# A change to a kernel

A Trainium2 kernel in raw Bass. Each change is traced through the code before it is run; then its result is given, and at the end why.

## The inputs

From the reference program:

~~~python
kernel_name = 'mk_flamingo_gated_d2_seqx_r4_41f237'
~~~

The reference program's inputs, by name, type and shape:

~~~text
x: float32 [2, 1024, 256]
ctx_1024: float32 [2, 77, 256]
fside_BxSxS2_0: float32 [2, 1024, 77]
g_xattn: float32 [2]
g_ffn: float32 [2]
L0_xattn_w_q: float32 [256, 256]
L0_xattn_w_k: float32 [256, 256]
L0_xattn_w_v: float32 [256, 256]
L0_xattn_w_o: float32 [256, 256]
L0_ffn_w1: float32 [1024, 256]
L0_ffn_w2: float32 [256, 1024]
L1_xattn_Wq: float32 [256, 256]
L1_xattn_bq: float32 [256]
L1_xattn_Wk: float32 [256, 256]
L1_xattn_bk: float32 [256]
L1_xattn_Wv: float32 [256, 256]
L1_xattn_bv: float32 [256]
L1_xattn_Wo: float32 [256, 256]
L1_xattn_bo: float32 [256]
L1_xattn_distance_scaling: float32 []
L1_ffn_router_w: float32 [8, 256]
L1_ffn_router_b: float32 [8]
L1_ffn_w1: float32 [8, 256, 1024]
L1_ffn_b1: float32 [8, 1024]
L1_ffn_w2: float32 [8, 1024, 256]
L1_ffn_b2: float32 [8, 256]
L1_ffn_gamma: float32 [256]
L1_ffn_beta: float32 [256]
~~~

## The kernel

This version passes the check below. Parts that the changes do not touch are left out, as marked.

~~~python
import numpy as np
from contextlib import ExitStack
import concourse.bass as bass
from concourse import mybir
F32, F16 = mybir.dt.float32, mybir.dt.float16
ALU = mybir.AluOpType
ACT = mybir.ActivationFunctionType
AX = mybir.AxisListType
B, S, D, H, KEYS, HID = 2, 1024, 256, 16, 77, 1024
HD = D // H
N = B * S
NT = N // 128
UR = 256
NU = N // UR
UPB = NU // B
DK = D // 128
FK = HID // 128
HH = H // 2
TPH = 5
KR = -(-HH * KEYS // TPH)
# ... lines 21 to 25 left out
GH = 4
QB = 2 * HD
QM = 3 * QB
# ... lines 29 to 32 left out
SX = 16.0
# ... lines 34 to 44 left out
EPS = 1e-5
def build(nc, io):
    es = ExitStack()
    with es:
        def sb(name, shape, dt=F32):
# ... lines 50 to 55 left out
        ones32 = sb("ones32", [128, 128])
# ... lines 57 to 59 left out
        pmask = sb("pmask", [128, 2])
# ... lines 61 to 81 left out
        bq_c = sb("bq_c", [128, DK]); bk_c = sb("bk_c", [128, DK]); b1_c = sb("b1_c", [128, FK])
        bqs = sb("bqs", [128, DK]); bks = sb("bks", [128, DK]); b1s = sb("b1s", [128, FK])
        bv_r = sb("bv_r", [1, D])
        orow = sb("orow", [128, 2, D])
        NSC = 5
        bc = sb("bc", [128, NSC + 2 * D])
# ... lines 88 to 99 left out
        v32 = sb("v32", [KEYS, B, D])
# ... lines 101 to 103 left out
        ktb = sb("ktb", [128, DK * B, GH, 2 * KR], F16)
# ... lines 105 to 107 left out
        wsum = sb("wsum", [128, 2]); ws = sb("ws", [128, 2]); wrs = sb("wrs", [128, 2, 2])
# ... lines 109 to 130 left out
        psD2, psBE, psA = psum("psD", 2), psum("psBE", 2), psum("psA", 4)
        psD = [psD2[:, i, :] for i in range(2)]
        psQ, psV, psX = psA[:, 0, :], psA[:, 1:3, :], psA[:, 3, :]
        psG = psA[:, 2, :]
# ... lines 135 to 147 left out
        d_ctx = sem("d_ctx"); d_row = sem("d_row"); d_col = sem("d_col")
# ... lines 149 to 152 left out
        s_const = sem("s_const")
        s_gate = sem("s_gate"); s_gsc = sem("s_gsc")
        s_abs = sem("s_abs"); s_wsp = sem("s_wsp"); s_ws = sem("s_ws"); s_tw = sem("s_tw");
        s_spl = sem("s_spl")
        s_sph = sem("s_sph")
        s_kp = sem("s_kp"); s_ks = sem("s_ks"); s_k32 = sem("s_k32"); s_v32 = sem("s_v32"); s_vp = sem("s_vp"); s_v = sem("s_v")
        s_vop = sem("s_vop"); s_vo = sem("s_vo"); s_kt = sem("s_kt"); s_ktl = sem("s_ktl")
        d_ktb = sem("d_ktb"); d_bb = sem("d_bb"); d_q = [sem(f"d_q{i}") for i in range(NQ)]
        s_ln = sem("s_ln"); s_bt = sem("s_bt"); s_bm = sem("s_bm"); s_bias = sem("s_bias")
# ... lines 162 to 169 left out
        A = [Stage(f"a{l}", "pq pm pmT psc ppv poT pwo pxT qhi qlo mx mTc exp phi plo norm oTh oTl res fac app xn dq q1 xTh xTl")
             for l in (0, 1)]
        F = Stage("f0", "pm1 phT pm2 pxT gelu amax q1 hTc res xn xb xTh xTl")
        E = Stage("f1", "pm1 pm2 relu hlo y fac xgb xb out")
        L0 = Stage("l0", "fac xn pxT xTh xTl")
        C_ONES, C_ID, C_HMASK, C_KTB, C_SEL, C_VM, C_ID16, C_IDM = range(1, 9)
# ... lines 176 to 182 left out
        def _(sp):
            def load_x(u):
                sp.dma_start(xs[:, 2 * u:2 * u + 2, :],
                             io["x"][u * UR:(u + 1) * UR, :].rearrange("(t p) d -> p t d", p=128)).then_inc(d_x[u], 16)
            def load_w(l, ws_):
                for w in ws_:
                    sp.dma_start(wraw[l, w][:, :, :], io[f"w{w}{l}"].rearrange("(c p) n -> p c n", p=128)).then_inc(d_w[l, w], 16)
            def key_blocks():
                sp.wait_ge(A[0]["psc"], 5 * NU)
                sp.wait_ge(s_kt, 8)
# ... lines 193 to 199 left out
                sp.wait_ge(s_ktl, 2)
# ... lines 201 to 209 left out
            def query_blocks(l, u):
                a, i = A[l], u % NQ
                sp.wait_ge(a["qhi"], u + 1)
                if l == 1 and u == 0:
                    sp.wait_ge(A[0]["psc"], 5 * NU)
# ... lines 215 to 217 left out
                if l == 1:
                    v = bT[1][BLO:KEYS, u * UR:(u + 1) * UR]
                    sp.dma_start(qb[QL:QL + KEYS - BLO, i, :, :, :].rearrange("p c g r -> p (c g) r"),
                                 v.unsqueeze(1).to_broadcast([KEYS - BLO, GH * DK, UR])).then_inc(d_q[i], 16)
                sp.wait_ge(a["qlo"], u + 1)
                head_pairs(l, u, 1, q[1])
            def shift_rows(l, u):
                a, i = A[l], u % NQ
                sp.wait_ge(a["mTc"], u + 1)
                for r in (0, 1):
                    sp.dma_start(qb[QM + r:QM + r + 1, i, :, :, :].rearrange("p c g r -> p (c g) r"),
                                 mT[r:H:2, u % 2, :]).then_inc(d_q[i], 16)
            sp.dma_start(ctxT[:, :, :], io["ctxT"].rearrange("(c p) k -> p c k", p=128)).then_inc(d_ctx, 16)
# ... lines 231 to 235 left out
                load_x(u)
            sp.dma_start(distN[:, :, :], io["distN"].rearrange("(t p) k -> p t k", p=128)).then_inc(d_dist, 16)
            sp.dma_start(distT[:, :], io["distT"]).then_inc(d_dist, 16)
# ... lines 239 to 244 stand in the diff
            sp.dma_start(tw2_raw[:, :, :], io["tw2"].rearrange("(c p) n -> p c n", p=128)).then_inc(d_tw2, 16)
# ... lines 246 to 257 stand in the diff
            query_blocks(0, 3)
            load_w(1, "qo")
            shift_rows(0, 3)
# ... lines 261 to 263 left out
            sp.wait_ge(s_bias, 2)
            sp.dma_start(bb[KEYS:128, :], bT[1][0:BLO, :]).then_inc(d_bb, 16)
            key_blocks()
            for u in range(NU):
                query_blocks(1, u)
                if u == 1:
                    sp.wait_ge(F["phT"], 2 * NU)
                    sp.wait_ge(F["amax"], NU)
                    sp.dma_start(ew1_raw[:, :, :], io["ew1"][0].rearrange("(c p) n -> p c n", p=128)).then_inc(d_ew1, 16)
                    sp.dma_start(ew2_raw[:, :, :], io["ew2"][0].rearrange("(c p) n -> p c n", p=128)).then_inc(d_ew2, 16)
                shift_rows(1, u)
            for u in range(NU):
                sp.wait_ge(E["out"], u + 1)
                sp.dma_start(io["out"][u * UR:(u + 1) * UR, :].rearrange("(t p) d -> p t d", p=128),
                             y32[:, u % 2, :, :]).then_inc(d_out[u % 2], 16)
            for i in (0, 1):
                sp.wait_ge(d_out[i], 16 * NU // 2)
        @block.gpsimd
        def _(pool):
            def link(i):
                n_pool[0] += 1
                i.then_inc(c_pool, 1)
                pool.wait_ge(c_pool, n_pool[0])
            def diag(t, v):
                link(nc.gpsimd.memset(t[:, :], 0.0))
                nc.gpsimd.affine_select(out=t[:, :], in_=t[:, :], compare_op=ALU.not_equal, fill=v, base=0,
                                        pattern=[[-1, 128]], channel_multiplier=1).then_inc(s_const, 1)
# ... lines 291 to 310 left out
            def factors_act(n, scale, done):
                g = factors(n, scale)
                link(nc.gpsimd.tensor_tensor(g[:, 6, :], g[:, 5, :], mv[:, n % 4, :, 0], ALU.mult))
                nc.gpsimd.tensor_scalar(g[:, 7, :], g[:, 6, :], -1.0, None, ALU.mult).then_inc(done, 1)
# ... lines 315 to 334 left out
            nc.gpsimd.memset(ones32[:, :], 1.0).then_inc(s_const, 1)
            diag(id32, 1.0)
            link(nc.gpsimd.memset(hmask[:, :], 1.0))
            link(nc.gpsimd.affine_select(out=hmask[:, :], in_=hmask[:, :], compare_op=ALU.is_ge, fill=0.0, base=0,
                                         pattern=[[-HD, HH]], channel_multiplier=1))
            nc.gpsimd.affine_select(out=hmask[:, :], in_=hmask[:, :], compare_op=ALU.is_ge, fill=0.0, base=HD - 1,
                                    pattern=[[HD, HH]], channel_multiplier=-1).then_inc(s_const, 1)
            rsqrt(0)
            rsqrt(1)
            pool.wait_ge(s_bm, 1)
            for g in range(GH):
                at = g * (2 * KEYS - KR)
                v = ktb[:, 0, g, at:at + 2 * KEYS].rearrange("p (h k) -> p h k", h=2)
                link(nc.gpsimd.affine_select(out=v, in_=v, compare_op=ALU.not_equal, fill=-SM, base=-QM,
# ... lines 349 to 351 left out
            i.then_inc(s_const, 1)
            link(nc.gpsimd.memset(selb[:, :], 0.0))
            selv = selb[:, 0:HH * KEYS].rearrange("p (h k) -> p h k", h=HH)
            link(nc.gpsimd.affine_select(out=selv, in_=selv, compare_op=ALU.not_equal, fill=SM, base=0,
                                         pattern=[[0, HH], [-1, KEYS]], channel_multiplier=1))
            nc.gpsimd.affine_select(out=selv[:, :, 0:BLO], in_=selv[:, :, 0:BLO], compare_op=ALU.not_equal, fill=SM,
                                    base=-KEYS, pattern=[[0, HH], [-1, BLO]], channel_multiplier=1)
            nc.gpsimd.memset(kt[:, :, :, HH * KEYS:KC], 0.0)
# ... lines 360 to 365 stand in the diff
                at = KR * t - KEYS * VH0[t]
                link(nc.gpsimd.affine_select(out=v, in_=v, compare_op=ALU.is_ge, fill=0.0, base=at,
                                             pattern=[[-KEYS, SLOTS]], channel_multiplier=1))
                i = nc.gpsimd.affine_select(out=v, in_=v, compare_op=ALU.is_ge, fill=0.0, base=KEYS - 1 - at,
                                            pattern=[[KEYS, SLOTS]], channel_multiplier=-1)
                if t < TPH - 1:
# ... lines 372 to 379 stand in the diff
                    return
                n = 5 * u + r
# ... lines 382 to 385 left out
            def attn_slot(l, s):
                plo(l, s - 2, 2)
                if 0 <= s - 4 < NU:
                    factors_act((1 + 2 * l) * NU + s - 4, (1.0, SX)[l], A[l]["fac"])
# ... lines 390 to 399 stand in the diff
            for u in range(NU):
                if u == 0:
# ... lines 402 to 406 left out
                normalise(2 * NU + u, xn[:, u % 2, :, :], u, SX).then_inc(F["xn"], 1)
                nc.gpsimd.tensor_tensor(xs[:, 2 * u:2 * u + 2, :], xs[:, 2 * u:2 * u + 2, :],
                                        orow[:, 0:1, :].to_broadcast([128, 2, D]), ALU.add).then_inc(F["xb"], 1)
# ... lines 410 to 412 left out
            for u in range(NU):
# ... lines 414 to 419 left out
                nc.gpsimd.tensor_tensor(xnk[:, 2 * u:2 * u + 2, :], xnk[:, 2 * u:2 * u + 2, :],
                                        orow[:, 1:2, :].to_broadcast([128, 2, D]), ALU.add).then_inc(E["xb"], 1)
                factors_dve(4 * NU + u, E["fac"])
        @block.scalar
        def _(act):
            a_ = nc.scalar.activation
            def tables_k(l):
                act.wait_ge(s_kp, l + 1)
                ge(act, s_ks, l)
                for c in range(DK):
                    src = psQ[:, c * 256:c * 256 + B * KEYS]
                    if l == 0:
                        i = a_(k32[:, c, :], src, ACT.Copy, scale=SK)
                    else:
                        i = a_(k32[:, c, :], src, ACT.Identity, scale=SK, bias=bks[:, c:c + 1])
                i.then_inc(s_k32, 1)
# ... lines 436 to 442 stand in the diff
                a_(xT[0][:, :, u * UR:(u + 1) * UR], bank[:, :].rearrange("p (c r) -> p c r", c=DK),
                   ACT.Copy).then_inc(stage["xTh"], 1)
            act.wait_ge(s_const, C_ONES)
            a_(epsc[:, 0:1], epsc[:, 1:2], ACT.Copy)
            def key_blocks():
                act.wait_ge(s_const, C_KTB)
                act.wait_ge(s_kt, 4)
                for g in range(GH):
                    rows = slice(g * QB, (g + 1) * QB)
                    cols = slice(g * 2 * KEYS, (g + 1) * 2 * KEYS)
                    at = slice(g * (2 * KEYS - KR), g * (2 * KEYS - KR) + 2 * KEYS)
                    for p in (0, 1):
                        act.dma_start(ktb[p * QB:(p + 1) * QB, :, g, at],
                                      kt[rows, :, :, cols].rearrange("p c b k -> p (c b) k")).then_inc(d_ktb, 16)
            def key_blocks_low():
                act.wait_ge(s_ktl, 1)
                for g in range(GH):
                    rows = slice(g * QB, (g + 1) * QB)
                    at = slice(g * (2 * KEYS - KR), g * (2 * KEYS - KR) + 2 * KEYS)
                    act.dma_start(ktb[2 * QB:QM, :, g, at],
                                  kml[rows, :, :, :].rearrange("p c b k -> p (c b) k")).then_inc(d_ktb, 16)
            def weights_hi(l, w):
                act.wait_ge(d_w[l, w], 16)
                a_(whl[l, w][0][:, :, :], wraw[l, w][:, :, :], ACT.Copy, scale=SW).then_inc(s_sph, 1)
            def ln0_applied(u):
                act.wait_ge(L0["fac"], u - 1)
                ge(act, L0["pxT"], u - 1)
                for j in (0, 1):
# ... lines 471 to 487 stand in the diff
                    a_(t, t, ACT.Ln, bias=b_).then_inc(s_ln, 1)
# ... lines 489 to 496 stand in the diff
                t = slice(r // 3 * NT // 2, (r // 3 + 1) * NT // 2)
                c = slice(r // 3 * N // 2, (r // 3 + 1) * N // 2)
                if s == 5 and r in (1, 4):
                    act.wait_ge(s_ln, 2)
                    act.wait_ge(s_gsc, 3)
                    a_(bN[:, t, :], distN[:, t, :], ACT.Copy, scale=dcol[:, 0:1])
                if s == 6 and r in (1, 4):
                    a_(bT[0][:, c], distT[:, c], ACT.Copy, scale=dcol[0:KEYS, 0:1]).then_inc(s_bt, 1)
                if s in (4, 5) and r == 3:
                    weights_hi(1, "qo"[s - 4])
            def expert_weights(s, r):
# ... lines 508 to 511 left out
                n = w[0].shape[1] // 2
                i = r // 3
                a_(w[0][:, i * n:(i + 1) * n, :], raw[:, i * n:(i + 1) * n, :], ACT.Copy, scale=SW).then_inc(s_sph, 1)
            def queries_hi(l, u):
# ... lines 516 to 523 left out
                i.then_inc(a["qhi"], 1)
            def outputs_hi(l, u):
# ... lines 526 to 528 left out
                a_(oT[0][:, u % 2, :, :], psX[:, :].rearrange("p (c r) -> p c r", c=DK), ACT.Copy).then_inc(a["oTh"], 1)
            def normalised(l, u):
                a = A[l]
                act.wait_ge(a["fac"], u + 1)
                if l == 0:
                    if u == 0:
                        act.wait_ge(L0["pxT"], NU)
# ... lines 536 to 564 left out
            def high(l, u, r):
                a, n = A[l], 5 * u + r
                if 0 <= u < NU:
                    act.wait_ge(a["exp"], n + 1)
                    ge(act, a["ppv"], 2 * (u - 1))
                    a_(ph[:, u % 2, 2 * r:2 * r + 2, :], p32[:, n % 4, :, :], ACT.Copy).then_inc(a["phi"], 1)
# ... lines 571 to 608 left out
            def ternary_first(s):
# ... lines 610 to 613 left out
                if u < NU:
                    for j in (0, 1):
# ... lines 616 to 621 left out
                        a_(h32[:, j, :], hps(n), ACT.Gelu, scale=dq1[:, n:n + 1]).then_inc(f["gelu"], 1)
                u = s - 1
                if 0 <= u < NU:
                    for j in (0, 1):
                        act.wait_ge(f["phT"], 2 * u + j + 1)
                        ge(act, f["pm2"], u - 1)
                        a_(hqT[:, u % 2, j, :, :], hTps(j), ACT.Identity, bias=epsc[:, 5:6]).then_inc(f["hTc"], 1)
            def ternary_second(s):
# ... lines 630 to 639 left out
                if 0 <= u < NU:
                    xT_hi(f, u, psX)
# ... lines 642 to 644 left out
            def expert_hidden(u, steps=range(4)):
# ... lines 646 to 650 left out
                for r in steps:
# ... lines 652 to 654 left out
                    for i2 in (0, 1):
                        c = 2 * r + i2
                        i = a_(ehT[0][:, u % 2, c, :], eps_(n)[:, i2 * UR:(i2 + 1) * UR], ACT.Relu,
                               scale=1.0 / SW, bias=b1s[:, c:c + 1])
                        i = a_(eh32[:, n % 4, i2, :], eps_(n)[:, i2 * UR:(i2 + 1) * UR], ACT.Relu,
                               scale=1.0 / SW, bias=b1s[:, c:c + 1])
# ... lines 661 to 672 stand in the diff
            for s in range(4, NU + 1):
                ternary_slot(s)
            queries_hi(1, 0)
# ... lines 676 to 691 left out
        def _(dve):
            v = nc.vector
            def link(i):
                n_dve[0] += 1
                i.then_inc(c_dve, 1)
                dve.wait_ge(c_dve, n_dve[0])
            def stats(n, src, eps=EPS):
# ... lines 699 to 703 left out
                link(i)
                v.tensor_scalar(lns[:, n % 4, 0, :], mv[:, n % 4, :, 1], eps, None, ALU.add).then_inc(s_var, 1)
            def refine(n, scale):
                g = lns[:, n % 4, :, :]
                dve.wait_ge(s_rs, n + 1)
                link(v.tensor_tensor(g[:, 2, :], g[:, 1, :], g[:, 1, :], ALU.mult))
                link(v.tensor_tensor(g[:, 3, :], g[:, 0, :], g[:, 2, :], ALU.mult))
                link(v.tensor_scalar(g[:, 4, :], g[:, 3, :], -0.5 * scale, 1.5 * scale, ALU.mult, ALU.add))
                link(v.tensor_tensor(g[:, 5, :], g[:, 4, :], g[:, 1, :], ALU.mult))
                return g[:, 5, :]
# ... lines 714 to 718 left out
            def xT_lo(stage, u, bank=psX):
                dve.wait_ge(stage["xTh"], u + 1)
                v.tensor_tensor(xT[1][:, :, u * UR:(u + 1) * UR], bank[:, :].rearrange("p (c r) -> p c r", c=DK),
                                xT[0][:, :, u * UR:(u + 1) * UR], ALU.subtract).then_inc(stage["xTl"], 1)
            def split_keys(l):
                dve.wait_ge(s_k32, l + 1)
                ge(dve, s_ktl, l)
# ... lines 726 to 732 stand in the diff
                                ksp[0][:, c:c + 1, b * KEYS:(b + 1) * KEYS].to_broadcast([128, HH, KEYS]),
                                hmask[:, :].unsqueeze(2).to_broadcast([128, HH, KEYS]), ALU.mult).then_inc(s_kt, 1)
            def tables_v(l, step):
                if step == 0:
                    dve.wait_ge(s_v32, l + 1)
                    ge(dve, s_vop, 4 * l)
                    link(v.tensor_copy(vsp[0][:, :, 0:D], v32[:, :, :]))
                    v.tensor_tensor(vsp[1][:, :, 0:D], v32[:, :, :], vsp[0][:, :, 0:D], ALU.subtract).then_inc(s_v, 1)
                    return
                b, hf = divmod(step - 1, 2)
                dve.wait_ge(s_vop, 4 * l + step)
                for p in (0, 1):
                    src = (psG, psX)[l][0:KR, p * 240:(p + 1) * 240].rearrange("p (t s d) -> p t s d", t=TPH, s=SLOTS)
                    i = v.tensor_tensor((vo, vlo)[p][:, b, hf, :, :, 0:HD], src,
                                        vm[:, :, :].unsqueeze(3).to_broadcast([KR, TPH, SLOTS, HD]), ALU.mult)
                i.then_inc(s_vo, 1)
                v.tensor_scalar(vo[:, b, hf, :, :, HD], vm[:, :, :], SM * SONE, None, ALU.mult).then_inc(s_vo, 1)
            def ln0_stats(u):
                dve.wait_ge(d_x[u], 16)
                stats(u, xs[:, 2 * u:2 * u + 2, :])
            def ln0_apply(u, r):
                ge(dve, L0["pxT"], u - 1)
                apply(u, xn[:, u % 2, :, :], xs[:, 2 * u:2 * u + 2, :], r).then_inc(L0["xn"], 1)
            def split_low(k, raw, hl):
                dve.wait_ge(s_sph, k)
                v.scalar_tensor_tensor(hl[1][:, :, :], raw[:, :, :], SW, hl[0][:, :, :],
                                       ALU.mult, ALU.subtract).then_inc(s_spl, 1)
            v.memset(ktb[:, :, :, :].rearrange("p n g k -> p (n g k)").bitcast(F32), 0.0).then_inc(s_bm, 1)
# ... lines 761 to 787 stand in the diff
                    dve.wait_ge(d_row, 16 * 7)
                    dve.wait_ge(d_col, 16 * 4)
                    v.tensor_scalar(gsc[:, :], gate[:, :], 1.0 / SY, None, ALU.mult)
                    v.tensor_scalar(bqs[:, :], bq_c[:, :], SY, None, ALU.mult)
                    v.tensor_scalar(bks[:, :], bk_c[:, :], SK, None, ALU.mult)
                    v.tensor_scalar(b1s[:, :], b1_c[:, :], SX, None, ALU.mult)
                    link(v.tensor_scalar(dcol[:, :], bc[:, 4:5], -1.0, None, ALU.mult))
                    link(v.tensor_tensor(dcol[:, :], dcol[:, :], bc[:, 4:5], ALU.max))
                    v.tensor_scalar(dcol[:, :], dcol[:, :], -SX, None, ALU.mult).then_inc(s_gsc, 1)
# ... lines 797 to 799 left out
                if r == 5:
                    v.tensor_scalar(orow[:, 0, :], orow[:, 0, :], gate[:, 1:2], None, ALU.mult)
# ... lines 802 to 808 stand in the diff
                raw, w = [t[:, :, :].rearrange("p c n -> p (c n)")[:, i * 512:(i + 1) * 512]
                          for t in ((tw1_raw, tw1), (tw2_raw, tw2))[k]]
                dve.wait_ge(s_abs, 2)
                link(v.tensor_scalar(w, raw, wrs[:, 1, k:k + 1], None, ALU.is_lt))
                v.scalar_tensor_tensor(w, raw, wrs[:, 0, k:k + 1], w, ALU.is_gt, ALU.subtract).then_inc(s_tw, 1)
# ... lines 814 to 818 left out
            def expert_weights_low(k, i):
                raw, w = ((ew1_raw, ew1), (ew2_raw, ew2))[k]
                c = slice(i * w[0].shape[1] // 2, (i + 1) * w[0].shape[1] // 2)
# ... lines 822 to 824 left out
            def quantise(l, u):
                a = A[l]
                dve.wait_ge(a["app"], u + 1)
                link(v.tensor_reduce(am[:, 0, :], xn[:, u % 2, :, :], AX.X, ALU.max, apply_absolute_value=True))
                link(v.tensor_scalar(am[:, 1, :], am[:, 0, :], EPS, 1.0 / 127.0, ALU.max, ALU.mult))
                ge(dve, a["q1"], u)
# ... lines 831 to 838 stand in the diff
                if s in (7, 8):
                    bias_low(s - 7)
                if s in (8, 9):
                    split_low(s - 5, wraw[1, "qo"[s - 8]], whl[1, "qo"[s - 8]])
                if s in (9, 10):
                    ternary_round(1, 2 * (s - 9))
                    ternary_round(1, 2 * (s - 9) + 1)
            def residual(l, u, ln):
# ... lines 847 to 851 left out
                v.scalar_tensor_tensor(x_u, psX[:, :].rearrange("p (j d) -> p j d", j=2), gsc[:, l:l + 1], x_u,
# ... lines 853 to 855 left out
            def queries_lo(l, u):
                a = A[l]
                dve.wait_ge(a["qhi"], u + 1)
                if l == 0:
                    i = v.tensor_tensor(q[1][:, u % 2, :, :].rearrange("p c r -> p (c r)"), psQ[:, :],
                                        q[0][:, u % 2, :, :].rearrange("p c r -> p (c r)"), ALU.subtract)
                for c in range(DK):
                    if l == 1:
                        i = v.scalar_tensor_tensor(q[1][:, u % 2, c, :], psQ[:, c * UR:(c + 1) * UR], bqs[:, c:c + 1],
                                                   q[0][:, u % 2, c, :], ALU.add, ALU.subtract)
                i.then_inc(a["qlo"], 1)
            def divide(l, u):
# ... lines 868 to 872 left out
                v.tensor_tensor(o32[:, u % 2, :, :].rearrange("p j (h d) -> p j h d", h=H), banks[:, :, :, 0:HD],
                                rec[:, :, :].unsqueeze(3).to_broadcast([128, 2, H, HD]), ALU.mult).then_inc(a["norm"], 1)
            def attn_slot(l, s, ln):
                a = A[l]
                for r in range(6):
                    j, k = divmod(r, 3)
                    if s < NU:
# ... lines 880 to 884 left out
                        v.tensor_reduce(mx[:, s % 2, j * H + 6 * k:j * H + 6 * k + hn],
                                        psBE[:, n % 2, 0:hn * KEYS].rearrange("p (h k) -> p h k", h=hn),
# ... lines 887 to 889 left out
                    if r == 1 and l == 1 and 0 <= s - 5 < NU:
                        xT_lo(a, s - 5, itb(l, s - 5))
                    if r == 5 and s + 1 < NU:
                        queries_lo(l, s + 1)
                    u = s - 3
                    if r == 3 and 0 <= u < NU:
                        dve.wait_ge(a["oTh"], u + 1)
                        v.tensor_tensor(oT[1][:, u % 2, :, :], psX[:, :].rearrange("p (c r) -> p c r", c=DK),
                                        oT[0][:, u % 2, :, :], ALU.subtract).then_inc(a["oTl"], 1)
                    if r == 4 and l == 0 and 0 <= s - 4 < NU:
                        quantise(l, s - 4)
                    if r == 3 and l == 0 and s > NU:
# ... lines 902 to 908 stand in the diff
                    if l == 0 and s == 1 and 1 <= r < 5:
# ... lines 910 to 916 stand in the diff
                    residual(l, s - 3, ln)
                if l == 0:
                    later_ends(s)
            def ternary_first(s):
                f = F
                u = s
                if u < NU:
# ... lines 924 to 928 left out
                    link(i)
                    link(v.tensor_scalar(g[:, 1, :], g[:, 0, :], EPS, 1.0 / 127.0, ALU.max, ALU.mult))
                    ge(dve, f["q1"], 2 * u)
                    v.reciprocal(g[:, 2, :], g[:, 1, :]).then_inc(f["amax"], 1)
                    v.tensor_scalar(dq2[:, 2 * u:2 * u + 2], g[:, 1, :], ws[:, 1:2], gate[:, 2:3], ALU.mult, ALU.mult)
                if 4 <= s < 8:
                    if s == 4:
                        dve.wait_ge(A[0]["ppv"], 2 * NU)
                    tables_v(1, s - 3)
# ... lines 938 to 965 left out
            def expert_sum(u):
# ... lines 967 to 971 left out
                v.scalar_tensor_tensor(y, xnk[:, 2 * u:2 * u + 2, :], SY / SX, acc_(u)[:, :].rearrange("p (j d) -> p j d", j=2),
                                       ALU.mult, ALU.add).then_inc(e["y"], 1)
                dve.wait_ge(e["y"], u + 1)
                stats(4 * NU + u, y, EPS * SY * SY)
            def expert_norm(u):
# ... lines 977 to 979 left out
                dve.wait_ge(e["fac"], u + 1)
                for j in (0, 1):
                    i = v.scalar_tensor_tensor(y[:, j, :], y[:, j, :], mv[:, n % 4, j, 0:1], gg[:, :], ALU.subtract, ALU.mult)
                link(i)
                dve.wait_ge(e["xgb"], u + 1)
                for j in (0, 1):
# ... lines 986 to 998 stand in the diff
                ternary_second(s)
                if s == 2:
                    split_keys(1)
                if s == 3:
                    tables_v(1, 0)
# ... lines 1004 to 1008 left out
            queries_lo(1, 0)
# ... lines 1010 to 1036 left out
        def _(pe):
            mm, tr = nc.tensor.matmul, nc.tensor.transpose
            def x_transposes(src, done, bank=psX):
# ... lines 1040 to 1043 left out
            def tables_k(l):
                pe.wait_ge(d_ctx, 16)
                pe.wait_ge(d_w[l, "k"], 16)
                if l == 1:
                    pe.wait_ge(A[0]["qlo"], NU)
                    pe.wait_ge(A[0]["xTh"], NU - 5)
                for c in range(DK):
                    for k in range(DK):
                        i = mm(psQ[:, c * 256:c * 256 + B * KEYS], wraw[l, "k"][:, k, c * 128:(c + 1) * 128],
                               ctxT[:, k, :], start=(c == 0 and k == 0), stop=(c == k == DK - 1))
                i.then_inc(s_kp, 1)
            def tables_v(l):
                pe.wait_ge(d_w[l, "v"], 16)
                if l == 1:
                    pe.wait_ge(d_col, 16 * 4)
# ... lines 1059 to 1065 stand in the diff
                    if l == 1:
                        i = mm(o, ones32[0:1, 0:KEYS], bv_r[:, :], start=False, stop=(b == 1))
                i.then_inc(s_vp, 1)
            def tables_vo(l, k):
                b, hf = divmod(k, 2)
                if k == 0:
                    pe.wait_ge(s_v, l + 1)
                else:
                    pe.wait_ge(s_vo, 8 * l + 2 * k - 1)
# ... lines 1075 to 1077 left out
                for p in (0, 1):
                    for t in range(TPH):
                        h0 = hf * HH + VH0[t]
                        i = mm((psG, psX)[l][0:KR, p * 240 + t * 48:p * 240 + t * 48 + 48], sel[:, t * KR:(t + 1) * KR],
                               vsp[p][:, b, h0 * HD:(h0 + SLOTS) * HD], start=(p == 0 and t == 0), stop=(p == 1 and t == TPH - 1))
                i.then_inc(s_vop, 1)
            def ln0_transposes(u):
                pe.wait_ge(L0["xn"], u + 1)
                if u > 1:
                    pe.wait_ge(L0["xTh"], u)
# ... lines 1088 to 1094 stand in the diff
            def scores(l, u, r):
                a, b = A[l], u // UPB
                if not 0 <= u < NU:
                    return
                if r == 0:
                    pe.wait_ge(d_q[u % NQ], QN[l] * (u // NQ + 1) + l * QN[0] * len(range(u % NQ, NU, NQ)))
                    if u == 0:
# ... lines 1102 to 1105 left out
                        pe.wait_ge(s_bm, 2)
# ... lines 1107 to 1109 left out
                for k in (0, 1):
                    hf, t = divmod(2 * r + k, TPH)
                    o = psD[n % 2][0:KR, k * UR:(k + 1) * UR]
                    first = k == 0
                    if l == 1:
                        mm(o, selb[:, t * KR:(t + 1) * KR], bb[:, u * UR:(u + 1) * UR], start=first, stop=False)
                        first = False
                    for g in range(max(t - 1, 0), min(t + 1, GH)):
                        i = mm(o, ktb[0:rows, hf * B + b, g, (t - g) * KR:(t - g + 1) * KR], qb[0:rows, u % NQ, hf, g, :],
                               start=first, stop=(k == 1 and g == min(t + 1, GH) - 1))
                        first = False
                i.then_inc(a["psc"], 1)
            def maxima(l, u, r):
                a, b = A[l], u // UPB
                j, k = divmod(r, 3)
                n = 6 * u + r
# ... lines 1126 to 1133 stand in the diff
                hn = (6, 6, 4)[k]
                first = True
                if l == 1:
                    mm(psBE[:, n % 2, 0:hn * KEYS], idm[:, :],
                       bN[:, 2 * u + j:2 * u + j + 1, :].to_broadcast([128, hn, KEYS]), start=True, stop=False)
                    first = False
                for hf, c0, c1, o0 in (((0, 0, 6, 0),), ((0, 6, 8, 0), (1, 0, 4, 2)), ((1, 4, 8, 0),))[k]:
                    i = mm(psBE[:, n % 2, o0 * KEYS:(o0 + c1 - c0) * KEYS], q[0][:, u % 2, hf, j * 128:(j + 1) * 128],
# ... lines 1142 to 1144 left out
            def values(l, u, j):
                a, b = A[l], u // UPB
                if not 0 <= u < NU:
                    return
                if j == 0:
                    if u == 0:
                        pe.wait_ge(s_vo, 8 * l + 8)
                    pe.wait_ge(a["phi"], 5 * u + 5)
# ... lines 1153 to 1159 stand in the diff
                        h0, hn = hf * HH + VH0[t], VHN[t]
                        o = psV[:, j, h0 * VW:(h0 + hn) * VW]
                        ov = o.rearrange("p (s c) -> p s c", c=VW)
                        w, wl = vo[:, b, hf, t, 0:hn, :], vlo[:, b, hf, t, 0:hn, :]
                        p_ = ph[:, u % 2, hf * TPH + t, rows_]
                        mm(o, p_, w.rearrange("p s c -> p (s c)"), start=(hf == 0 and t == 0), stop=False,
                           skip_group_check=True)
                        mm(ov[:, :, 0:HD], p_, wl, start=False, stop=False, skip_group_check=True)
                        i = mm(o, pl[:, u % 2, hf * TPH + t, rows_], w.rearrange("p s c -> p (s c)"), start=False,
                               stop=(hf == 1 and t == TPH - 1), skip_group_check=True)
                i.then_inc(a["ppv"], 1)
            def project(l, u):
# ... lines 1172 to 1175 left out
                for j in (0, 1):
                    o = psX[:, j * D:(j + 1) * D]
                    first = j == 0
                    for c in range(DK):
                        for x_, w_ in ((0, 0), (0, 1), (1, 0)):
                            i = mm(o, oT[x_][:, u % 2, c, j * 128:(j + 1) * 128], w[w_][:, c, :], start=first,
                                   stop=(j == 1 and c == DK - 1 and x_ == 1))
                            first = False
                i.then_inc(a["pwo"], 1)
            def queries(l, u):
                a = A[l]
# ... lines 1187 to 1192 stand in the diff
                w = whl[l, "q"]
                for c in range(DK):
                    for k in range(DK):
                        for x_, w_ in ((xh, 0), (xl, 0), (xh, 1)):
                            i = mm(psQ[:, c * UR:(c + 1) * UR], w[w_][:, k, c * 128:(c + 1) * 128], x_[:, k, :],
                                   start=(c == 0 and k == 0 and x_ is xh and w_ == 0), stop=(c == k == DK - 1 and w_ == 1))
                i.then_inc(a["pq"], 1)
            def input_transposed(l, u):
# ... lines 1201 to 1203 left out
                if itb(l, u) is psX:
                    pe.wait_ge(a["res"], min(u + 2, NU))
                else:
                    pe.wait_ge(a["qhi"], min(u + 6, NU))
                    pe.wait_ge(a["qlo"], min(u + 6, NU))
# ... lines 1209 to 1222 left out
            def outputs_transposed(l, u):
# ... lines 1224 to 1226 left out
                if u == 0:
                    pe.wait_ge((L0, F)[l]["xTl"], NU)
# ... lines 1229 to 1246 left out
            def attn_slot(l, s):
                a = A[l]
                for r in range(6):
# ... lines 1250 to 1262 left out
                    if l == 0 and r == 3 and s == NU - 1:
                        tables_k(1)
                    if l == 0 and r == 3 and s == NU:
                        tables_v(1)
                    if r == 3 and l == 0 and s > NU:
                        ternary_first(s - NU - 1)
                    if r in (2, 4) and l == 1 and NU < s < NU + 3:
# ... lines 1270 to 1281 stand in the diff
                        project(l, s - 3)
                values(l, s - 2, 0)
                if s < NU:
# ... lines 1285 to 1291 stand in the diff
                    pe.wait_ge(s_spl, (1, 4)[l])
                    if l == 0:
                        pe.wait_ge(s_k32, 1)
                    if l == 1:
                        pe.wait_ge(s_const, C_IDM)
# ... lines 1297 to 1299 left out
            def ternary_first(s):
# ... lines 1301 to 1305 left out
                if s == 1:
                    pe.wait_ge(s_v32, 2)
# ... lines 1308 to 1332 left out
            def ternary_second(s):
# ... lines 1334 to 1346 left out
                if 0 <= u < NU:
                    pe.wait_ge(f["xn"], u + 1)
                    if u < 4:
                        pe.wait_ge(s_vo, 8 + 2 * u + 1)
# ... lines 1351 to 1356 left out
            def expert_hidden(u, steps=range(4)):
# ... lines 1358 to 1363 left out
                for r in steps:
# ... lines 1365 to 1368 left out
                    for i2 in (0, 1):
                        c = slice((2 * r + i2) * 128, (2 * r + i2 + 1) * 128)
                        for k in range(DK):
                            for x_, w_ in ((xh, 0), (xl, 0), (xh, 1)):
                                i = mm(eps_(n)[:, i2 * UR:(i2 + 1) * UR], ew1[w_][:, k, c], x_[:, k, :],
# ... lines 1374 to 1376 left out
            def expert_out(u):
# ... lines 1378 to 1382 left out
                for j in (0, 1):
                    o = acc_(u)[:, j * D:(j + 1) * D]
                    for c in range(FK):
                        for x_, w_ in ((0, 0), (0, 1), (1, 0)):
                            i = mm(o, ehT[x_][:, u % 2, c, j * 128:(j + 1) * 128], ew2[w_][:, c, :],
                                   start=(j == 0 and c == 0 and x_ == 0 and w_ == 0),
                                   stop=(j == 1 and c == FK - 1 and x_ == 1))
# ... lines 1390 to 1395 stand in the diff
                attn_slot(0, NU + 1 + s)
                ternary_second(s)
            for s in range(4, NU + 1):
# ... lines 1399 to 1423 left out
def kernel(**inputs):
# ... lines 1425 to 1445 left out
    io = {k: nc.dram_tensor(f"in_{k}", v.shape, mybir.dt.from_np(v.dtype), kind="ExternalInput").ap()
          for k, v in arrays.items()}
    io["out"] = nc.dram_tensor("out_0", (N, D), F32, kind="ExternalOutput").ap()
# ... lines 1449 to 1451 left out
~~~

## The check

Each version is built for the chip and then run in the instruction-level simulator with its race detector on. The run must end, and the outputs must be finite and agree with the reference within bounds. A version can fail by a data race, a semaphore race, a deadlock, NaN or inf, wrong values, a read of memory that it has not written, or a refusal by the build. The simulator fills memory that was never written with NaN and refuses most reads of bytes that still belong to an earlier tile. The race detector takes semaphore waits and drains, with what follows from them, as order. Queue order serves between TensorE's matmuls and transposes, except in the row-tile case below; on another engine it does not order a compute instruction's write after an earlier compute instruction's read, whatever the distance. It also counts as data races, when nothing orders them, two engines on one PSUM bank and 32-partition quadrant, reads included; two matmuls from different row tiles of one tiling mode into one bank and quadrant; and two Pool instructions in which different Q7 cores both read or both write the same 16 partitions, the cores being counted from each operand's start partition. A wait on an engine's compute instruction covers its earlier compute instructions. Most reads of SBUF or PSUM bytes last written under another tensor's name are refused, padding included.

## Change 1, to the kernel above

~~~diff
--- before.py
+++ after.py
@@ -239,6 +239,12 @@
             for u in (4, 5):
                 load_x(u)
             sp.dma_start(tw1_raw[:, :, :], io["tw1"].rearrange("(c p) n -> p c n", p=128)).then_inc(d_tw1, 16)
+            for o, name in ((bc[:, 0:2], "g_xattn"), (bc[:, 2:4], "g_ffn"), (bc[:, 4:5], "dscale"),
+                            (bc[:, NSC:NSC + D], "gamma"), (bc[:, NSC + D:], "beta"), (orow[:, 0, :], "bo"),
+                            (orow[:, 1, :], "b2")):
+                sp.dma_start(o, io[name].to_broadcast([128, o.shape[1]])).then_inc(d_row, 16)
+            for o, name in ((bq_c, "bq"), (bk_c, "bk"), (b1_c, "b1"), (bv_r, "bv")):
+                sp.dma_start(o[:, :], io[name]).then_inc(d_col, 16)
             query_blocks(0, 0)
             for u in (6, 7):
                 load_x(u)
@@ -246,12 +252,6 @@
             shift_rows(0, 0)
             query_blocks(0, 1)
             shift_rows(0, 1)
-            for o, name in ((bc[:, 0:2], "g_xattn"), (bc[:, 2:4], "g_ffn"), (bc[:, 4:5], "dscale"),
-                            (bc[:, NSC:NSC + D], "gamma"), (bc[:, NSC + D:], "beta"), (orow[:, 0, :], "bo"),
-                            (orow[:, 1, :], "b2")):
-                sp.dma_start(o, io[name].to_broadcast([128, o.shape[1]])).then_inc(d_row, 16)
-            for o, name in ((bq_c, "bq"), (bk_c, "bk"), (b1_c, "b1"), (bv_r, "bv")):
-                sp.dma_start(o[:, :], io[name]).then_inc(d_col, 16)
             query_blocks(0, 2)
             load_w(1, "kv")
             shift_rows(0, 2)
@@ -360,6 +360,8 @@
             nc.gpsimd.memset(vsp[0][:, :, D:D + HD], 0.0)
             nc.gpsimd.memset(vsp[1][:, :, D:D + HD], 0.0).then_inc(s_const, 1)
             keys_low(0)
+            for u in (2, 3):
+                factors_act(u, SX, L0["fac"])
             link(nc.gpsimd.memset(vm[:, :, :], 1.0 / SM))
             for t in range(TPH):
                 v = vm[:, t, :]
@@ -372,8 +374,6 @@
                     link(i)
             i.then_inc(s_const, 1)
             diag(id16, 1.0)
-            for u in (2, 3):
-                factors_act(u, SX, L0["fac"])
             def plo(l, u, r):
                 a = A[l]
                 if not 0 <= u < NU:
@@ -390,10 +390,11 @@
                 for u, r in ((s - 2, 3), (s - 2, 4), (s - 1, 0), (s - 1, 1)):
                     plo(l, u, r)
             for s in range(NU + 4):
-                if s in (0, 1):
-                    for u in (2 * s + 4, 2 * s + 5):
-                        factors_act(u, SX, L0["fac"])
+                if s < 3:
+                    factors_act((4, 5, 7)[s], SX, L0["fac"])
                 attn_slot(0, s)
+                if s == 1:
+                    factors_act(6, SX, L0["fac"])
                 if s == 3:
                     diag(idm, SM)
             pool.wait_ge(s_gsc, 3)
@@ -436,7 +437,7 @@
             def tables_v(l):
                 act.wait_ge(s_vp, l + 1)
                 ge(act, s_v, l)
-                a_(v32[:, :, :], (psBE[:, 0, :], psQ)[l][0:KEYS, :].rearrange("p (b d) -> p b d", b=B), ACT.Copy,
+                a_(v32[:, :, :], psA[0:KEYS, 1 - l, :].rearrange("p (b d) -> p b d", b=B), ACT.Copy,
                    scale=SV).then_inc(s_v32, 1)
             def xT_hi(stage, u, bank=psX):
                 act.wait_ge(stage["pxT"], u + 1)
@@ -471,17 +472,17 @@
                     i = a_(xn[:, u % 2, j, :], xs[:, 2 * u + j, :], ACT.Identity, scale=lns[:, u % 4, 5, j:j + 1],
                            bias=lns[:, u % 4, 7, j:j + 1])
                 i.then_inc(L0["xn"], 1)
+            tables_k(0)
             weights_hi(0, "q")
-            tables_k(0)
-            tables_v(0)
             xT_hi(L0, 0, psX)
             xT_hi(L0, 1, psG)
-            weights_hi(0, "o")
             def setup(s, r):
+                if (s, r) in ((1, 4), (2, 4), (3, 1)):
+                    xT_hi(L0, 2 * s + 1, psX)
                 if s < 3 and r == 4:
-                    xT_hi(L0, 2 * s + 2, psX)
-                if s < 3 and r == 2:
                     ln0_applied(2 * s + 2)
+                if s in (1, 2) and r == 1:
+                    ln0_applied(2 * s + 1)
                 if s == 1 and r in (0, 2):
                     act.wait_ge(d_dist, 32)
                     t, b_ = ((distN, epsc[:, 1:2]), (distT, epsc[0:KEYS, 1:2]))[r // 2]
@@ -489,8 +490,8 @@
                 if s == 2 and r == 5:
                     act.wait_ge(d_row, 16 * 7)
                     a_(gate[:, :], bc[:, 0:4], ACT.Tanh).then_inc(s_gate, 1)
-                if (s, r) in ((1, 5), (2, 1)):
-                    k = s - 1
+                if s in (2, 3) and r == 5:
+                    k = s - 2
                     raw, w, d = ((tw1_raw, tw1, d_tw1), (tw2_raw, tw2, d_tw2))[k]
                     act.wait_ge(d, 16)
                     a_(w[:, :, :], raw[:, :, :], ACT.Abs, accum_out=wsum[:, k:k + 1]).then_inc(s_abs, 1)
@@ -661,12 +662,16 @@
                     i.then_inc(e["relu"], 1)
             queries_hi(0, 0)
             key_blocks()
+            tables_v(0)
             key_blocks_low()
             for s in range(NU + 1):
                 attn_slot(0, s)
                 if s < 3:
-                    ln0_applied(2 * s + 3)
-                    xT_hi(L0, 2 * s + 3, psX)
+                    xT_hi(L0, 2 * s + 2, psX)
+                if s == 0:
+                    weights_hi(0, "o")
+                if s == 2:
+                    ln0_applied(7)
             for s in range(4):
                 attn_slot(0, NU + 1 + s)
                 ternary_second(s)
@@ -726,7 +731,7 @@
                 link(v.tensor_copy(ksp[0][:, :, :], k32[:, :, :]))
                 v.tensor_tensor(ksp[1][:, :, :], k32[:, :, :], ksp[0][:, :, :], ALU.subtract).then_inc(s_ks, 1)
             def keys_high(l, i):
-                c, b = divmod(i, B)
+                b, c = divmod(i, DK)
                 if l == 1 and i == 0:
                     dve.wait_ge(A[0]["pm"], 6 * NU)
                 v.tensor_tensor(kt[:, c, b, 0:HH * KEYS].rearrange("p (h k) -> p h k", h=HH),
@@ -761,27 +766,30 @@
             ln0_stats(0)
             ln0_stats(1)
             ln0_apply(0, refine(0, SX))
+            split_keys(0)
             ln0_apply(1, refine(1, SX))
             dve.wait_ge(s_const, C_HMASK)
             v.tensor_reduce(pmask[:, :], hmask[:, :].rearrange("p (g r) -> p r g", r=2), AX.X, ALU.max)
             split_low(1, wraw[0, "q"], whl[0, "q"])
-            split_keys(0)
             xT_lo(L0, 0, psX)
             for i in range(4):
                 keys_high(0, i)
-            xT_lo(L0, 1, psG)
-            ln0_stats(2)
-            ln0_stats(3)
-            dve.wait_ge(s_const, C_KTB)
-            v.tensor_copy(ktb[QM:, 1:, :, :].rearrange("p n g k -> p n (g k)"),
-                          ktb[QM:, 0:1, :, :].rearrange("p n g k -> p n (g k)").to_broadcast([128 - QM, DK * B - 1, GH * 2 * KR])
-                          ).then_inc(s_bm, 1)
+            def key_rows():
+                dve.wait_ge(s_const, C_KTB)
+                v.tensor_copy(ktb[QM:, 1:, :, :].rearrange("p n g k -> p n (g k)"),
+                              ktb[QM:, 0:1, :, :].rearrange("p n g k -> p n (g k)").to_broadcast(
+                                  [128 - QM, DK * B - 1, GH * 2 * KR])).then_inc(s_bm, 1)
             def ln0_steps(s, r):
-                u = 2 * s + 2 + r // 3
-                if r % 3 == 2 and u + 2 < NU:
-                    ln0_stats(u + 2)
-                if r == 5:
-                    xT_lo(L0, 2 * s + 2, psX)
+                if (s, r) in ((0, 2), (0, 3), (0, 5), (1, 1), (1, 5), (2, 1)):
+                    ln0_stats({(0, 2): 2, (0, 3): 3, (0, 5): 4, (1, 1): 5, (1, 5): 6, (2, 1): 7}[s, r])
+                if (s, r) in ((1, 5), (2, 5), (3, 1)):
+                    xT_lo(L0, 2 * s + 1, psX)
+                if (s, r) == (0, 0):
+                    xT_lo(L0, 1, psG)
+                if (s, r) == (0, 1):
+                    queries_lo(0, 0)
+                if (s, r) == (0, 4):
+                    key_rows()
             def small_columns(r):
                 if r == 0:
                     dve.wait_ge(s_gate, 1)
@@ -802,7 +810,7 @@
                     v.tensor_scalar(orow[:, 1, :], orow[:, 1, :], SX, None, ALU.mult).then_inc(s_gsc, 1)
             def ternary_scales():
                 dve.wait_ge(s_wsp, 1)
-                link(v.tensor_scalar(ws[:, :], psG[:, 0:2], 1.0 / (D * HID), EPS, ALU.mult, ALU.max))
+                link(v.tensor_scalar(ws[:, :], psQ[:, 0:2], 1.0 / (D * HID), EPS, ALU.mult, ALU.max))
                 v.tensor_scalar(wrs[:, 0, :], ws[:, :], 0.5, None, ALU.mult)
                 v.tensor_scalar(wrs[:, 1, :], ws[:, :], -0.5, None, ALU.mult).then_inc(s_ws, 1)
             def ternary_round(k, i):
@@ -831,8 +839,8 @@
                 v.reciprocal(am[:, 2, :], am[:, 1, :]).then_inc(a["xn"], 1)
                 v.tensor_scalar(dq1[:, 2 * u:2 * u + 2], am[:, 1, :], ws[:, 0:1], None, ALU.mult).then_inc(a["dq"], 1)
             def later_stages(l, s, r):
-                if l == 0 and 3 <= s < 7 and r == 5:
-                    ternary_round(0, s - 3)
+                if l == 0 and 4 <= s < 8 and r == 5:
+                    ternary_round(0, s - 4)
                 if l == 1 and 4 <= s < 8 and r == 5:
                     expert_weights_low(*divmod(s - 4, 2))
             def later_ends(s):
@@ -902,7 +910,7 @@
                         ternary_first(s - NU - 1)
                     if r in (2, 4) and l == 1 and NU < s < NU + 3:
                         expert_hidden(s - NU - 1, (r - 2, r - 1))
-                    if l == 0 and s < 3:
+                    if l == 0 and s < 4:
                         ln0_steps(s, r)
                     if l == 0 and s == 3 and r in (0, 2, 5):
                         small_columns(r)
@@ -910,7 +918,7 @@
                         if r == 1:
                             dve.wait_ge(s_const, C_VM)
                         tables_v(l, r)
-                    if l == 0 and s == 2 and r == 5:
+                    if l == 0 and s == 4 and r == 0:
                         ternary_scales()
                     later_stages(l, s, r)
                 if 0 <= s - 3 < NU:
@@ -986,13 +994,13 @@
                     i = v.scalar_tensor_tensor(y[:, j, :], y[:, j, :], lns[:, n % 4, 5, j:j + 1], xgb[:, u % 2, j, :],
                                                ALU.mult, ALU.add)
                 i.then_inc(e["out"], 1)
-            queries_lo(0, 0)
             for s in range(NU + 1):
                 attn_slot(0, s, NU)
                 if s < 3:
-                    xT_lo(L0, 2 * s + 3, psX)
+                    xT_lo(L0, 2 * s + 2, psX)
                 if s == 0:
                     tables_v(0, 0)
+                if s == 1:
                     split_low(2, wraw[0, "o"], whl[0, "o"])
             for s in range(4):
                 attn_slot(0, NU + 1 + s, NU)
@@ -1059,7 +1067,7 @@
                     pe.wait_ge(A[0]["xTh"], NU - 4)
                     pe.wait_ge(s_k32, 2)
                 for b in range(B):
-                    o = (psBE[:, 0, :], psQ)[l][0:KEYS, b * D:(b + 1) * D]
+                    o = psA[0:KEYS, 1 - l, b * D:(b + 1) * D]
                     for k in range(DK):
                         i = mm(o, ctxT[:, k, b * KEYS:(b + 1) * KEYS], wraw[l, "v"][:, k, :],
                                start=(b == 0 and k == 0), stop=(b == 1 and k == DK - 1 and l == 0))
@@ -1088,7 +1096,6 @@
                     pe.wait_ge(L0["xTl"], u)
                 x_transposes(xn[:, u % 2, :, :], L0["pxT"], psG if u == 1 else psX)
             tables_k(0)
-            tables_v(0)
             pe.wait_ge(s_const, C_ID)
             ln0_transposes(0)
             ln0_transposes(1)
@@ -1126,8 +1133,9 @@
                 if r == 0:
                     pe.wait_ge(a["qhi"], u + 1)
                     if u == 0:
+                        pe.wait_ge(s_kt, 4 * l + 2)
+                    if u == UPB:
                         pe.wait_ge(s_kt, 4 * l + 4)
-                        pe.wait_ge(s_v32, l + 1)
                 ge(pe, a["mx"], n - 1)
                 if r == 0:
                     ge(pe, a["mTc"], u)
@@ -1153,7 +1161,7 @@
                     pe.wait_ge(a["plo"], 5 * u + 5)
                     ge(pe, a["norm"], u)
                     if l == 0 and u == 0:
-                        pe.wait_ge(s_ws, 1)
+                        pe.wait_ge(s_v32, 1)
                 rows_ = slice(j * 128, (j + 1) * 128)
                 for hf in (0, 1):
                     for t in range(TPH):
@@ -1187,6 +1195,8 @@
                 ge(pe, a["qhi"], u)
                 ge(pe, a["qlo"], u)
                 ge(pe, a["xTh"], u - 5)
+                if l == 0 and u == 5:
+                    pe.wait_ge(s_ws, 1)
                 if l == 1:
                     ge(pe, a["xTl"], u - 5)
                 xh, xl = parts(xT, u)
@@ -1270,12 +1280,13 @@
                         expert_hidden(s - NU - 1, (r - 2, r - 1))
                     if l == 0 and s == 1 and 1 <= r < 5:
                         tables_vo(l, r - 1)
-                    if l == 0 and s < 3 and r == 3:
-                        ln0_transposes(2 * s + 2)
-                    if l == 0 and s == 2 and r == 4:
+                    if l == 0 and (s, r) in ((1, 3), (2, 3), (3, 0)):
+                        ln0_transposes(2 * s + 1)
+                    if l == 0 and s == 4 and r == 0:
                         pe.wait_ge(s_abs, 2)
-                        pe.wait_ge(s_vo, 8)
-                        mm(psG[:, 0:2], ones32[:, :], wsum[:, :], start=True, stop=True).then_inc(s_wsp, 1)
+                        pe.wait_ge(A[0]["qhi"], 5)
+                        pe.wait_ge(A[0]["qlo"], 5)
+                        mm(psQ[:, 0:2], ones32[:, :], wsum[:, :], start=True, stop=True).then_inc(s_wsp, 1)
                     if r == 4 and 0 <= s - 3 < NU:
                         if s == 3 and l == 0:
                             pe.wait_ge(s_spl, 2)
@@ -1285,7 +1296,7 @@
                     shifts_transposed(l, s)
                 values(l, s - 2, 1)
                 if l == 0 and s < 3:
-                    ln0_transposes(2 * s + 3)
+                    ln0_transposes(2 * s + 2)
             def before(l, u):
                 pe.wait_ge((L0, F)[l]["xTl"], u + 1)
                 if u == 0:
@@ -1390,6 +1401,7 @@
                 i.then_inc(e["pm2"], 1)
             before(0, 0)
             queries(0, 0)
+            tables_v(0)
             for s in range(NU + 1):
                 attn_slot(0, s)
             for s in range(4):
~~~

### Trace

1. The hunks in order.
- SP: the `bc`/`orow` and bias-column loads (`d_row`, `d_col`) move ahead of `query_blocks(0, 0)`.
- Pool: `factors_act(2)` and `(3)` move ahead of `vm` and `id16`; 4, 5, 7 go before slots 0, 1, 2, and 6 after slot 1.
- ACT and PE: `tables_v(0)` uses PSUM `psA` bank 1 instead of `psBE` bank 0, and is issued later.
- ACT: `tables_k(0)` comes first; `xT_hi` and `ln0_applied` are re-slotted; the abs sums go to (2,5) and (3,5); `weights_hi(0,"o")` goes after slot 0.
- DVE: `split_keys(0)` is earlier; `keys_high` is batch-major; `key_rows`, the stats, `xT_lo` and `queries_lo(0,0)` go into slots; scales go to (4,0), `ternary_round` to slots 4..7, and `split_low(2)` after slot 1.
- PE: the maxima waits are split by batch; `values` waits `s_v32`; the weight-sum matmul goes to `psQ` at (4,0); `queries(0,5)` waits `s_ws`; LayerNorm transposes are re-slotted.

2. SP loads. Their targets are first writes with no wait before them. ACT's tanh waits `d_row` 112, and DVE waits 112 and `d_col` 64, both full totals. An intermediate count is never used, so the earlier issue is harmless.

3. Does bank 1 of `psA` have another owner? `psV = psA[:, 1:3, :]`, so bank 1 is `psV[:,0]`; `psG` is bank 2. For l=0 the expression `1 - l` is 1, for l=1 it is 0, which is `psQ` as before. PE writes bank 1 after `queries(0,0)`, ACT reads it after `s_vp` 1, and the next printed writer is `values(0,0)`, which waits `s_v32` 1. DVE meanwhile reads `psG` for `xT_lo(L0,1,psG)`, another bank. The collision rule of the Trainium skill's PSUM page goes by bank and quadrant, so these do not meet.

4. Was the removed `s_v32` wait in `maxima` still needed? It protected `psBE` bank 0 for l=0, which is no longer used by the tables. For l=1 the `psQ` user is guarded by the printed `pe.wait_ge(s_v32, 2)` in `ternary_first`. Closed.

5. `keys_high`: `b, c = divmod(i, DK)` gives i=0,1 → b=0, c=0,1 and i=2,3 → b=1. Maxima for u=0 waits 2 (6 for l=1), both chunks of batch 0. At u=UPB=4, r=0, it waits 4 (8). ACT's key blocks still wait 4 and SP's wait 8. The index swap therefore matches its readers.

6. `split_keys(0)` between the two applies: it needs `s_k32` 1, ACT's first table work, fed by `tables_k(0)`, PE's first item. `queries(0,0)` overwrites `psQ` only after the printed `s_k32` wait. No cycle.

7. Can Pool stall someone by waiting in `factors_act(2)` before `vm` and `id16`? It needs `ln0_stats(2)` at DVE (0,2), and `(3)` at (0,3). The printed `C_VM` waiter is DVE (1,1). `keys_low(0)`, which releases `key_blocks_low`, stays before the factors. `s_const` increments keep their order, so the numbering holds. PE's use of `id16` is left out; printed PE items up to (0,3) use `id32`.

8. LayerNorm chain.
- u=2: stats (0,2), applied (0,4) with `fac` 1; transposes, hi and lo after slot 0.
- u=3: applied (1,1), `fac` 2 and `pxT` 2; transposes (1,3), hi (1,4), lo (1,5).
- u=4: stats (0,5), Pool before slot 0, applied (1,4) after `xT_hi(3)`; transposes after slot 1 wait `xTl` 4, supplied at (1,5).
- u=5: stats (1,1), applied (2,1) with `fac` 4; transposes (2,3), hi (2,4), lo (2,5).
- u=6: stats (1,5), Pool after `attn_slot(0,1)`, applied (2,4) with `fac` 5.
- u=7: stats (2,1), Pool before slot 2, applied after slot 2 with `pxT` 6; transposes (3,0), hi and lo (3,1).

Increment orders agree on all four engines.

9. Does Pool's u=6 factor close a loop? It follows `plo(0,0)` and `plo(0,1)`, which need ACT's high parts of unit 0. Their slot is left out, but Pool's own placement puts them in slot 1, ahead of ACT (2,4). No loop shows.

10. Slot reuse modulo 4. Stats 6 rewrites `mv`/`lns` slot 2 at DVE (1,5), before that step's `xT_lo(3)`. Is ACT's read for u=2 ordered? `xT_lo(2)` after slot 0 waited `xTh` 3, which follows `ln0_applied(2)` at ACT (0,4). Stats 7 at (2,1) follows `xT_lo(3)`, which waited `xTh` 4, behind `ln0_applied(3)` at (1,1). Stats 4 at (0,5) follows `xT_lo(0)`, whose chain passes through apply 0; stats 5 likewise through `xT_lo(1)`. Closed by these waits.

11. `psX` afterwards: `outputs_transposed(0,0)` waits L0 `xTl` 8, now given at DVE (3,1), and `oTl` is taken at (3,3). Its exact r is left out; a place after r=1 fits, and the printed lines show no conflict.

12. `queries_lo(0,0)` at (0,1): `queries(0,1)` needs `qlo` 1. That call's r is left out; DVE takes `queries_lo(s+1)` at r=5, which fits a late call. `psG` is rewritten by `tables_vo(0,0)` after `s_v` 1, issued on DVE after `xT_lo(1)`.

13. `key_rows` writes partitions 96..127, while the block DMAs fill rows below 96; `scores` waits `s_bm` 2. Scores of unit 0 depend on `mTc`, so they come after slot 0's maxima and (0,4) is early enough.

14. Weight sum: PE (4,0) waits `s_abs` 2 (ACT (3,5)) and `qhi`/`qlo` 5, the latter from DVE (3,5). DVE reads `psQ` after `s_wsp`; `queries(0,5)` waits `s_ws` 1. `ws` is used by `quantise(0,0)` at (4,4), after its own links, and `wrs` at (4,5), after those links. The Trainium skill says DRAIN does not make a same-engine read-after-write safe; the links do. Four rounds in slots 4..7 precede `ternary_first` at slot 9.

15. `split_low(2)` after slot 1 waits `s_sph` 2, posted by ACT after slot 0; `project(0,0)` in slot 3 waits `s_spl` 2. Consistent.

16. Every printed buffer and bank has a closing wait. The riskiest new access is the `psQ` weight sum between queries 4 and 5, closed by `qhi`/`qlo` 5 and `pe.wait_ge(s_ws, 1)`. What remains is a possible deadlock from the left-out places of `queries` and `outputs_transposed`. A pass is expected.

Verdict before the run: it passes the check (chance of passing: 77 in 100).

### Result

The version failed with a data race.

~~~text
RaceCondition: Single-core race (core 0)
READ(pmask) without proper synchronization with prior op WRITE(pmask) which is DVE instruction #26, but this READ is only synchronized with DVE instructions through #19.
Prior Instruction I-2544 : DVE TensorReduce wait:S[s_const]>=3 out=[dt.float32@pmask_set:[[2, 128], [1, 2]]] in=[dt.float16@hmask_set:[[8, 128], [1, 2], [2, 4]]] op=AluOpType.max axis=AxisListType.X 
Current Instruction I-481 :  PL TensorScalarPtr wait:S[s_ks]>=1 out=[dt.float16@km_lo_set:[[616, 128], [154, 4], [1, 77]]] in=[dt.float16@ksp_lo_set:[[308, 128], [1, 308]], dt.float32@pmask_set:[[2, 128], [1, 1]]] op0=AluOpType.mult reverse0=False op1=AluOpType.bypass reverse1=False apply_transpose=False is_tensor_scalar_addr=False is_scalar_tensor_tensor=False is_tensor_tensor_scan=False negate_second_output=False 
~~~

## Trying a fix

The message sets Pool's multiply (I-481), which reads `pmask` after `s_ks` 1, against DVE's `tensor_reduce` that writes it, instruction #26. The wait covers DVE only through #19. The Pool instruction writes `km_lo`, so it likely belongs to `keys_low(0)`. Nothing else in the message orders the read after the `pmask` write. Before the change `split_keys(0)` stood after that reduce, and its `s_ks` increment therefore covered `pmask` too. The change moved `split_keys(0)` between the two applies, so `s_ks` 1 is now posted before the reduce. A repair has to place the reduce before that increment. Moving the `C_HMASK` wait and the reduce ahead of `split_keys(0)` does so and keeps the keys early; returning `split_keys(0)` would undo that aim.

~~~diff
--- before.py
+++ after.py
@@ -767,8 +767,8 @@
             ln0_stats(1)
             ln0_apply(0, refine(0, SX))
+            dve.wait_ge(s_const, C_HMASK)
+            v.tensor_reduce(pmask[:, :], hmask[:, :].rearrange("p (g r) -> p r g", r=2), AX.X, ALU.max)
             split_keys(0)
             ln0_apply(1, refine(1, SX))
-            dve.wait_ge(s_const, C_HMASK)
-            v.tensor_reduce(pmask[:, :], hmask[:, :].rearrange("p (g r) -> p r g", r=2), AX.X, ALU.max)
             split_low(1, wraw[0, "q"], whl[0, "q"])
             xT_lo(L0, 0, psX)
~~~

The `s_ks` 1 increment now follows the `pmask` reduce on DVE, and a wait on an engine's compute instruction covers its earlier compute instructions, so Pool's read is ordered. The earlier `C_HMASK` wait closes no loop: Pool posts it before `rsqrt(0)`, on which `refine(0, SX)` likely already waited. No count or buffer changes. The remaining risk is a second race or a deadlock hidden behind this first one, in the re-slotted steps or left-out lines. Chance of passing: 77 in 100.

The patched version passed the check.

The run confirms that placing the `pmask` reduce ahead of the `s_ks` increment removes the race; the patched version was not run on a chip. The patch cures the fault and keeps `split_keys(0)` ahead of the second apply. `split_keys(0)` and that apply now queue behind the `C_HMASK` wait and the reduce. The try said that a repair has to place the reduce before that increment; that is too strict, since an increment of the reduce's own, or a later DVE increment, waited for by Pool ahead of its read would order the pair too. That the reader is `keys_low(0)`, and that `refine` already waited on Pool's `rsqrt(0)`, are guesses at left-out lines.

## Why change 1 failed

By the check's own rule, a wait on an engine's compute instruction covers that engine's earlier compute instructions, and none of its later ones. The `pmask` write carries no increment of its own, so before the change its place in DVE's queue, ahead of `split_keys(0)`, protected it.

A chip could be harmed. Engines run independently and synchronize only through semaphores, as the Trainium skill's architecture page says. Between the increment and the mask write, DVE still has to run `ln0_apply(1, refine(1, SX))`, which waits for its own inputs. Pool could multiply by unwritten `pmask` bytes. Not run on a chip.

The trace in hindsight. Step 6 fell short. It took up "`split_keys(0)` between the two applies", asked only whether `s_k32` 1 would arrive and whether `psQ` would be overwritten too early, and closed with "No cycle". It never asked what `s_ks` 1 had been covering for its waiter. Step 7 touched the other end, "`keys_low(0)`, which releases `key_blocks_low`", and checked only its position on Pool.

The diff shows `split_keys(0)` leaving its place after `v.tensor_reduce(pmask[:, :], ...)`, and the increment `.then_inc(s_ks, 1)` is printed. A consumer of `pmask` on another engine had to be covered by some later DVE increment, and in the old order `s_spl` and then `s_ks` came next. Pool's `keys_low(0)` was a natural candidate to look at, although its body is left out.

Step 16's statement that every printed buffer has a closing wait was false for `pmask`, which no step had traced. The deadlock it feared showed in neither run: the first ended in a race, and the patched version passed.

To carry over. When an instruction that carries a semaphore increment is moved earlier on its queue, list every instruction it jumps over, reads as well as writes, especially those with no increment of their own, and check whether waiters on that semaphore relied on it to cover them.
